# A change to a kernel

A Trainium2 kernel in raw Bass. Each change is traced through the code before it is run; then its result is given, and at the end why.

## The inputs

From the reference program:

~~~python
kernel_name = 'mk_adj_resnorm_d2_adj_r2_12ec9a'
~~~

The reference program's inputs, by name, type and shape:

~~~text
x: float32 [4096, 128]
adj: float32 [4096, 4096]
L0_gnn_gcn_w: float32 [128, 128]
L0_gnn_gcn_b: float32 [128]
L0_gnn_ln_g: float32 [128]
L0_gnn_ln_b: float32 [128]
L0_gnn_w_in: float32 [128, 512]
L0_gnn_conv_w: float32 [256, 4]
L0_gnn_conv_b: float32 [256]
L0_gnn_w_xp: float32 [256, 40]
L0_gnn_w_dt: float32 [8, 256]
L0_gnn_b_dt: float32 [256]
L0_gnn_A_log: float32 [256, 16]
L0_gnn_D_skip: float32 [256]
L0_gnn_w_out: float32 [256, 128]
L1_gnn_x2: float32 [4096, 128]
L1_gnn_eps1: float32 [1]
L1_gnn_eps2: float32 [1]
L1_gnn_W1: float32 [3, 128, 128]
L1_gnn_b1: float32 [3, 128]
L1_gnn_W2: float32 [3, 128, 128]
L1_gnn_b2: float32 [3, 128]
L1_gnn_Wm: float32 [128, 256]
L1_gnn_bm: float32 [128]
~~~

## The kernel

This version passes the check below. Parts that the changes do not touch are left out, as marked.

~~~python
import concourse.bass as bass
from concourse import mybir
from contextlib import ExitStack
F32 = mybir.dt.float32
ALU = mybir.AluOpType
ACT = mybir.ActivationFunctionType
P = 128
N = 4096
D = 128
T = 512
NC = N // T
JT = T // P
G = 2
Q = 32
S = 16
R = 8
KC = 4
HALO = KC - 1
L = 3
NBLK = N // T
RING = 4
SLOTS = 4
SLOTS_C = 3
AHEAD = 2
KEEP = 5
EPS = 1e-5
PIECES = 2
STAGES = 4
MOVES_0 = 2
WARM, WARM_W = 2, 256
LOG_EXP = "natural_log_exp_and_others"
ROW_B = 16
ROW_DT = (0, 64)
XP = 64
XP_ROWS = 16 + 2 * S
PACK = {}
_at = 0
for _n, _w in (("gcn_w", D), ("w_in", 4 * P), ("w_xp", G * (R + 2 * S)), ("w_out", G * D),
               ("W1", L * D), ("W2", L * D), ("Wm", 2 * D),
               ("ln_g", 1), ("ln_b", 1), ("conv_w", G * KC), ("conv_b", G),
               ("D_skip", G), ("A_log", G * S), ("b1", L), ("b2", L)):
    PACK[_n] = (_at, _at + _w)
    _at += _w
PACK_W = _at
def row(what, n, columns):
    return [(what, n, m) for m in columns]
ALL = range(NBLK)
ONE, X, X2, X1, DOUBLE = ("x", "x2"), ("x",), ("x2",), ("x1",), ("x2", "x1")
def mixed(*lists):
    return [b for q in range(max(len(p) for p in lists)) for p in lists for b in p[q:q + 1]]
RAMP = row(X, 0, ALL)
FILL_BLOCKS = row(X, 1, ALL)
FILL = {"gcn": 10, "in_x": 7, "x_proj": 3, "dt": 12}
CHUNK_BLOCKS = [
    [(("x2", "x"), 2, 0)] + row(ONE, 2, ALL[1:]) + row(ONE, 3, ALL[:2]),
    row(ONE, 3, ALL[2:]) + row(ONE, 4, ALL[:4]),
    row(ONE, 4, ALL[4:]) + row(X, 5, ALL) + row(X1, 2, (0, 1)) + row(X, 6, (0,)) + row(X1, 3, (0, 1)),
    row(X, 6, (1,)) + row(X1, 4, (0, 1)) + mixed(row(X, 6, ALL[2:]), row(X2, 0, ALL[3:])) + row(DOUBLE, 0, ALL[:3]),
    row(X, 7, (0,)) + row(DOUBLE, 1, (0, 1)) + mixed(row(X, 7, ALL[1:]), row(X2, 1, ALL[4:])) + row(DOUBLE, 1, (2, 3)),
    row(DOUBLE, 5, ALL[:4]) + row(X2, 5, (5, 6)) + row(DOUBLE, 5, (4,)) + row(X2, 5, (7,))
    + row(X1, 2, (2, 3, 4)) + row(X1, 4, (2, 3, 4)) + row(X1, 3, (2, 3, 4)),
    row(DOUBLE, 6, (0,)) + row(X1, 7, (0, 1)) + row(DOUBLE, 6, ALL[1:5]) + row(X2, 6, (6, 7)) + row(DOUBLE, 6, (5,))
    + row(X1, 0, (3, 4, 5)) + row(X1, 1, (4, 5)),
    row(X2, 7, (0, 1)) + row(DOUBLE, 7, ALL[2:6]) + row(X2, 7, (7,)) + row(DOUBLE, 7, (6,))
    + row(X1, 2, (5, 6)) + row(X1, 3, (5, 6)) + row(X1, 4, (5, 6)),
]
AFTER_BLOCKS = row(X1, 0, (6,)) + row(X1, 1, (6,)) + row(X1, 6, (6,)) + row(X1, 5, (5, 6))
TAIL_BLOCKS = [b for n in range(NC) for b in row(X1, n, (NC - 1,))]
X2_ROWS = (2, 3, 4, 0, 1, 5, 6, 7)
X1_FIRST = (0, 1, 5, 6)
SUMS = [("two", 2, (0, 1)), ("two", 3, (0, 1)),
        ("two", 4, (0, 1)), ("two", 0, (0, 1, 2)),
        ("two", 1, (0, 1)), ("two", 1, (2, 3)),
        ("x", 5, (0, 1, 2, 3, 4)), ("x", 2, (2, 3, 4)), ("two", 4, (2, 3, 4)), ("x", 3, (2, 3, 4)),
        ("two", 7, (0, 1)), ("x", 6, (0, 1, 2, 3, 4, 5)), ("two", 0, (3, 4, 5)), ("x", 1, (4, 5)),
        ("x", 7, (2, 3, 4, 5, 6)), ("two", 2, (5, 6)), ("x", 3, (5, 6)), ("two", 4, (5, 6)),
        ("x", 0, (6,)), ("x2", 1, (6,)), ("two", 6, (6,)), ("x", 5, (5, 6))]
SUMS += [(("x2", "x")[n % 2], n, (NC - 1,)) for n in range(NC)]
BANK = [bank for bank, _, _ in SUMS]
LOADS = RAMP + FILL_BLOCKS
FIRST = []
for _blocks in CHUNK_BLOCKS:
    FIRST.append(len(LOADS))
    LOADS = LOADS + _blocks
AFTER_AT = len(LOADS)
LOADS = LOADS + AFTER_BLOCKS
TAIL_AT = len(LOADS)
LOADS = LOADS + TAIL_BLOCKS
assert sorted((part, n, m) for what, n, m in LOADS for part in what) == sorted(
    (part, n, m) for part in ("x", "x1", "x2") for n in range(NC) for m in range(NBLK))
def chunk_blocks(c):
    return CHUNK_BLOCKS[c]
def block_steps(blk):
    return [(part, jt) for part in blk[0] for jt in range(JT)]
def blocks_with(part, n):
    return [i for i, blk in enumerate(LOADS) if part in blk[0] and blk[1] == n]
FIRST_OF = {(part, n): blocks_with(part, n)[0] for part in ("x", "x2") for n in range(NC)}
LAST_OF = {(part, n): blocks_with(part, n)[-1] for part in ("x", "x2") for n in range(NC)}
X2_DOUBLE = [n for n in X2_ROWS if LOADS[LAST_OF["x2", n]][0] == DOUBLE]
SUM_OF = {i: next(q for q, (_, n, ms) in enumerate(SUMS) if blk[1] == n and blk[2] in ms)
          for i, blk in enumerate(LOADS) if "x1" in blk[0]}
OPENS = [min(i for i in SUM_OF if SUM_OF[i] == q) for q in range(len(SUMS))]
CLOSES = [max(i for i in SUM_OF if SUM_OF[i] == q) for q in range(len(SUMS))]
assert CLOSES == sorted(CLOSES)
def sum_before(no):
    return max([q for q in range(no) if BANK[q] == BANK[no]], default=-1)
def origin(c):
    return 4
def mlps(c):
    if c == 0:
        return []
    if c < NC - 1:
        return [(c - 1, (25, 27, 29, 31))]
    return [(6, (6, 9, 12, 15)), (7, (22, 24, 26, 28))]
def chain_steps(c):
    table = {}
    def put(unit, half, name, n):
        table.setdefault((unit, half), []).append((name, n))
# ... lines 119 to 129 left out
COST = {"z": 2, "out": 2, "in_x": 2}
# ... lines 131 to 143 left out
    done, at, units = 0.0, 0, []
# ... lines 145 to 157 left out
BLOCKS = [spread_blocks(c) for c in range(NC)]
def unit_of(i, q):
    return next(((c, u) for c in range(NC) for u in range(S) for h in range(2)
                 for b, lo, hi in BLOCKS[c][u][h] if b == i and lo <= q < hi), None)
UNIT_OF = {i: unit_of(i, len(block_steps(LOADS[i])) - 1) for i in range(FIRST[0], FIRST[-1] + len(chunk_blocks(NC - 1)))}
def rows_complete(n, part):
    i = LAST_OF[part, n]
    return unit_of(i, block_steps(LOADS[i]).index((part, JT - 1)))
FIRST_SUM = [q for q, (_, n, _) in enumerate(SUMS) if all(SUMS[p][1] != n for p in range(q))]
def last_two(c, unit):
    return max([q for q, i in enumerate(CLOSES) if BANK[q] == "two" and i in UNIT_OF and UNIT_OF[i] < (c, unit)],
               default=-1)
def sums_here(c, unit):
    before = (c, unit - 1) if unit else (c - 1, S - 1)
    return [no for no, i in enumerate(CLOSES) if UNIT_OF.get(i) == before]
for _no, _i in enumerate(OPENS):
    if BANK[_no] == "two" and _i in UNIT_OF:
        _c, _u = unit_of(_i, block_steps(LOADS[_i]).index(("x1", 0)))
        assert UNIT_OF[CLOSES[_no]][0] == _c and (_c, _u) >= (_c, 1)
        assert _c == NC - 1 or UNIT_OF[CLOSES[_no]][1] < origin(_c) + 2 or _u > origin(_c) + 5
def two_layer_graph_kernel(nc, blocks, x_d, x2_d, pack_d, w_dt_d, eps1_d, eps2_d, bm_d, gb_d, rows_d, out_d):
    ctx = ExitStack()
    with ctx:
        def sb(name, shape, dt=F32):
            return ctx.enter_context(nc.sbuf_tensor(name, shape, dt))
        def pb(name, shape=(P, T)):
            return ctx.enter_context(nc.psum_tensor(name, list(shape), F32))
        def sem(name):
            return ctx.enter_context(nc.semaphore(name))
        x_s = sb("x_s", [P, N // P, D])
        x2_s = sb("x2_s", [P, N // P, D])
# ... lines 189 to 202 left out
        ax2 = sb("ax2", [P, 2, T])
# ... lines 204 to 208 left out
        x1 = sb("x1", [P, KEEP, JT, D])
# ... lines 210 to 216 left out
        A = sb("A", [P, G, S])
# ... lines 218 to 229 left out
        def w(name):
            return pack[:, PACK[name][0]:PACK[name][1]]
# ... lines 232 to 243 left out
        p_x2 = pb("p_x2")
# ... lines 245 to 250 left out
        bm_tiles = bm[:, :].rearrange("p (t n) -> p t n", t=1).to_broadcast([P, JT, D])
        def both(row):
            return row.rearrange("p (g t) -> p g t", g=1).to_broadcast([P, G, T])
        s_pack, s_wdt, s_consts_in = sem("s_pack"), sem("s_wdt"), sem("s_consts_in")
        s_xs = [sem(f"s_xs{i}") for i in range(NBLK)]
        s_x2s = [sem(f"s_x2s{i}") for i in range(NBLK)]
        s_zero, s_A, s_idle = sem("s_zero"), sem("s_A"), sem("s_idle")
        s_wx3, s_scales, s_one_row = (sem(n) for n in ("s_wx3", "s_scales", "s_one_row"))
        s_bxzp, s_win, s_bias = (sem(n) for n in ("s_bxzp", "s_win", "s_bias"))
        s_tile = [sem(f"s_tile{i}") for i in range(PIECES * JT)]
        s_blk = [sem(f"s_blk{i}") for i in range(RING)]
        s_blk_used = sem("s_blk_used")
        s_rows, s_dA = sem("s_rows"), sem("s_dA")
        s_spread = [sem(f"s_spread{i}") for i in range(SLOTS)]
        s_spread_C = [sem(f"s_spread_C{i}") for i in range(SLOTS_C)]
        s_bmul, s_scan, s_cmul = sem("s_bmul"), sem("s_scan"), sem("s_cmul")
        s_state, s_acc = sem("s_state"), sem("s_acc")
        s_px, s_px2, s_ax, s_ax2 = (sem(n) for n in ("s_px", "s_px2", "s_ax", "s_ax2"))
        s_sum_first, s_pick, s_row_0, s_h0, s_gcn, s_gb, s_relu, s_hst, s_hrs, s_norm, s_turn, s_h = (sem(n) for n in (
            "s_sum_first", "s_pick", "s_row_0", "s_h0", "s_gcn", "s_gb", "s_relu", "s_hst", "s_hrs", "s_norm", "s_turn", "s_h"))
        s_xc, s_halo, s_xcopy, s_xcv, s_tap, s_conv, s_u = (sem(n) for n in (
            "s_xc", "s_halo", "s_xcopy", "s_xcv", "s_tap", "s_conv", "s_u"))
        s_z, s_zcopy, s_gate = sem("s_z"), sem("s_zcopy"), sem("s_gate")
        s_dbcp, s_xpart, s_xsum, s_dbc = (sem(n) for n in ("s_dbcp", "s_xpart", "s_xsum", "s_dbc"))
        s_dtp, s_abs, s_sp, s_dtsum, s_dt, s_dtu, s_yinit = (sem(n) for n in (
            "s_dtp", "s_abs", "s_sp", "s_dtsum", "s_dt", "s_dtu", "s_yinit"))
        s_ysum, s_yg, s_o, s_r, s_stats, s_rv, s_shift, s_x1 = (sem(n) for n in (
            "s_ysum", "s_yg", "s_o", "s_r", "s_stats", "s_rv", "s_shift", "s_x1"))
        s_mm2, s_mr2, s_res0, s_res1, s_two_add = (sem(n) for n in ("s_mm2", "s_mr2", "s_res0", "s_res1", "s_two_add"))
        s_l, s_f, s_mg, s_fr, s_fst, s_fv, s_fin, s_fin_dve = (sem(n) for n in (
            "s_l", "s_f", "s_mg", "s_fr", "s_fst", "s_fv", "s_fin", "s_fin_dve"))
        s_out = [sem(f"s_out{i}") for i in range(STAGES)]
        def wait(eng, s, value):
            if value > 0:
                eng.wait_ge(s, value)
        def filled(i):
            return s_blk[i % RING], 16 * (i // RING + (i % RING >= PIECES))
        def sum_bank(no):
            return {"two": p_two, "x": p_x, "x2": p_x2}[BANK[no]]
        def stage(k):
            return dtu[:, k % STAGES // 2, k % 2, :].rearrange("p (t n) -> p t n", t=JT)
        def last_r(k):
            return prod[:, k % 4 // 2, k % 2, :].rearrange("p (t n) -> p t n", t=JT)
        def fcount(k, l):
            done = 0
            for t in range(NC + 5):
                for ll in (2, 1, 0):
                    kk = t - 1 - ll
                    if 0 <= kk < NC:
                        done += 1
                        if (kk, ll) == (k, l):
                            return done
            return 0
        def normalise(eng, k, tiles, part, s_done):
            if k >= STAGES:
                eng.wait_ge(s_out[k % STAGES], 16 * (k // STAGES))
            eng.wait_ge(s_fv, 2 * part + 2)
            for q in tiles:
                last = eng.tensor_scalar(stage(k)[:, q, :], last_r(k)[:, q, :], mv[:, k % 4, q, 0:1],
                                         rstd[:, k % 4, q:q + 1], ALU.subtract, ALU.mult)
            last.then_inc(s_done, 1)
        def end_parts(k):
            if not 0 <= k < NC:
                return []
            if k < NC - 1:
                return [(k, slice(0, JT))]
            return [(k, slice(0, JT // 2)), (k + 1, slice(JT // 2, JT))]
        def sums_of_y(i):
            return (S - 1) * (i // S) + min(i % S + 1, S - 1) if i >= 0 else 0
        pick = x1[0:XP_ROWS, 0, 0, :]
        def layer_bank(l):
            return (p_dA[0][:, :], p_dA[1][:, :], p_h[:, 0, :])[l]
        def merge_bank(part):
            return (p_h[:, 1, :], p_m[:, :])[part % 2].rearrange("p (t n) -> p t n", t=JT)
        block = ctx.enter_context(nc.Block())
        @block.sync
        def _(sp_):
            def load(i):
                _, n, m = LOADS[i]
                wait(sp_, s_blk_used, i - RING + 1)
                sp_.dma_start(ring[:, i % RING, :, :], blocks[n, m]).then_inc(s_blk[i % RING], 16)
            for i in range(PIECES):
                for jt in range(JT):
                    sp_.dma_start(ring[:, i, jt, :], blocks[0, i, :, jt]).then_inc(s_tile[JT * i + jt], 16)
            for k in range(PIECES, NBLK):
                load(k)
            for row in ROW_DT:
                sp_.dma_start(w_dt[row:row + R + 1, :], w_dt_d).then_inc(s_wdt, 16)
            sp_.dma_start(scale1[:, :], eps1_d).then_inc(s_consts_in, 16)
            sp_.dma_start(scale2[:, :], eps2_d).then_inc(s_consts_in, 16)
            sp_.dma_start(bm[:, :], bm_d).then_inc(s_consts_in, 16)
            sp_.dma_start(gb[:, :], gb_d).then_inc(s_consts_in, 16)
            for k in range(NBLK):
                load(NBLK + k)
                sp_.dma_start(x2_s[:, JT * k:JT * (k + 1), :], x2_d[k]).then_inc(s_x2s[k], 16)
            for i in range(2 * NBLK, len(LOADS)):
                load(i)
            for k in range(NC - 1):
                if k < NC - 2:
                    sp_.wait_ge(s_fin, k + 1)
                else:
                    sp_.wait_ge(s_fin_dve, 1)
                sp_.dma_start(out_d[k], stage(k)).then_inc(s_out[k % STAGES], 16)
            k = NC - 1
            for h, s_done, value in ((0, s_fin, NC - 1), (1, s_fin_dve, 2)):
                tiles = slice(h * JT // 2, (h + 1) * JT // 2)
                sp_.wait_ge(s_done, value)
                sp_.dma_start(out_d[k][:, tiles, :], stage(k)[:, tiles, :]).then_inc(s_out[k % STAGES], 16)
            for q in range(STAGES):
                sp_.wait_ge(s_out[q], 16 * (NC // STAGES + (q == k % STAGES)))
        @block.tensor
        def _(pe):
            def first(i, part, jt):
                _, n, m = LOADS[i]
                bank, tiles, s_taken, taken = ((p_x, x_s, s_ax, n) if part == "x" else
                                               (p_x2, x2_s, s_ax2, X2_ROWS.index(n)))
                opens = jt == 0 and i == FIRST_OF[part, n]
                closes = jt == JT - 1 and i == LAST_OF[part, n]
                if opens:
                    wait(pe, s_taken, taken)
                if part == "x2" and jt == 0 and i < FIRST[1]:
                    pe.wait_ge(s_x2s[m], 16)
                return pe.matmul(bank[:, :], tiles[:, JT * m + jt, :], ring[:, i % RING, jt, :],
                                 start=opens, stop=closes)
            def sum_taken(no):
                if no in FIRST_SUM:
                    pe.wait_ge(s_sum_first, FIRST_SUM.index(no) + 1)
                elif no >= 0:
                    pe.wait_ge(s_two_add, sum(1 for q in range(no + 1) if q not in FIRST_SUM))
            def second(i, jt, chunk, unit):
                _, n, m = LOADS[i]
                no = SUM_OF[i]
                opens = jt == 0 and i == OPENS[no]
# ... lines 384 to 386 left out
                if opens:
# ... lines 388 to 390 left out
                    elif BANK[no] == "x2":
                        pe.wait_ge(s_ax2, NC)
                    else:
                        pe.wait_ge(s_zcopy, G * (chunk + 1))
                        if unit > origin(chunk) and chunk + 1 < NC:
                            pe.wait_ge(s_dtu, G * (chunk + 1) + 1)
                return pe.matmul(sum_bank(no)[:, :], x1[:, m % KEEP, jt, :], ring[:, i % RING, jt, :],
                                 start=opens, stop=closes)
            def block_part(i, lo, hi, chunk=NC - 1, unit=S):
                steps = block_steps(LOADS[i])
                if lo == 0 and i >= PIECES:
                    pe.wait_ge(*filled(i))
                for q in range(lo, hi):
                    part, jt = steps[q]
                    last = second(i, jt, chunk, unit) if part == "x1" else first(i, part, jt)
                    if q == len(steps) - 1:
                        last.then_inc(s_blk_used, 1)
                    elif part in ("x", "x2") and jt == JT - 1 and i == LAST_OF[part, LOADS[i][1]]:
                        last.then_inc(s_px if part == "x" else s_px2, 1)
            def adjacency(c, unit, half):
                for i, lo, hi in BLOCKS[c][unit][half]:
                    block_part(i, lo, hi, c, unit)
            def step(name, n):
                if name == "gcn":
# ... lines 415 to 419 left out
                    for t in range(JT):
                        last = pe.matmul(p_m4[:, t, :], ax[:, n % 2, P * t:P * (t + 1)], gcn_w, start=True, stop=True)
                    last.then_inc(s_gcn, 1)
                elif name == "in_x":
                    pe.wait_ge(s_h, n + 1)
                    if n == 0:
                        pe.wait_ge(s_h0, 1)
                        pe.wait_ge(s_win, 1)
                    pe.matmul(p_m[:, :], w_in[:, 0:P], hr[:, :], start=True, stop=True).then_inc(s_xc, 1)
# ... lines 429 to 461 left out
                elif name == "mlp0":
                    pe.wait_ge(s_ax2, n + 1)
                    if n < 6:
                        pe.wait_ge(s_dtu, G * (n + 3))
                    elif n == 6:
                        pe.wait_ge(s_r, NC - 1)
                    else:
                        pe.wait_ge(s_res0, n)
                    pe.matmul(p_m[:, :], W2[:, 0, :], ax2[:, n % 2, :], start=True, stop=True).then_inc(s_mm2, 1)
                elif name in ("mlp1", "mlp2"):
                    l = int(name[3])
                    pe.wait_ge(s_mr2, L * n + l)
                    pe.matmul(p_m[:, :], W2[:, l, :], mb[:, (l - 1) % 2, :], start=True, stop=True).then_inc(s_mm2, 1)
                elif name == "mlp3":
                    pe.wait_ge(s_mr2, L * n + L)
                    for t in range(JT):
                        last = pe.matmul(p_m4[:, t, :], mb[:, 0, P * t:P * (t + 1)], Wm[:, 1, :],
                                         start=True, stop=True)
                    last.then_inc(s_mm2, 1)
            pe.wait_ge(s_idle, 1)
            for _ in range(WARM):
                pe.matmul(p_m[:, 0:WARM_W], sq[:, 0:P], sq[:, 0:WARM_W], start=True, stop=True)
            for k in range(NBLK):
                if k:
                    pe.wait_ge(s_xs[k], 16)
                if k < PIECES:
                    for jt in range(JT):
                        pe.wait_ge(s_tile[JT * k + jt], 32 if k == 0 and jt < 2 else 16)
                        block_part(k, jt, jt + 1)
                else:
                    block_part(k, 0, JT)
            pe.wait_ge(s_pack, 16)
            for q in range(2 * G):
                last = pe.matmul(p_h[:, 1, q:q + 1], w_in[:, P * q:P * (q + 1)], w("ln_b"), start=True, stop=True)
            last.then_inc(s_bxzp, 1)
            pe.wait_ge(s_wx3, 1)
            pe.wait_ge(s_wdt, 32)
            tile = 0
            for name in ("gcn", "in_x", "x_proj", "dt"):
                step(name, 0)
                if name == "dt":
                    pe.wait_ge(s_pick, 2)
                    pe.matmul(p_h[:, 0, :], pick, dbc[0:XP_ROWS, :], start=True, stop=True).then_inc(s_row_0, 1)
                for _ in range(FILL.get(name, 0)):
                    block_part(NBLK + tile // JT, tile % JT, tile % JT + 1)
# ... lines 507 to 543 left out
        def _(act):
            def decay(c, unit):
                i = S * c + unit
                if unit == 0:
                    act.wait_ge(s_dt, G * (c + 1))
                for g in range(G):
                    wait(act, s_scan, G * (i - 1) + g + 1)
                    act.activation(p_dA[g][:, :], dt_[:, c % 2, g, :], ACT.Exp,
                                   scale=A[:, g, unit:unit + 1]).then_inc(s_dA, 1)
            def spread_row(i):
                c, unit = i // S, i % S
                if unit == 0 or i == 1:
                    act.wait_ge(s_rows, 16 * (c + 1))
                wait(act, s_bmul, i - SLOTS + 1)
                q = (i - 1) % SLOTS
                act.dma_start(spread[:, q, :],
                              rows_d[c % 2, unit:unit + 1, :].to_broadcast([P, T])).then_inc(s_spread[q], 16)
            def spread_row_C(i):
                c, unit = i // S, i % S
                if unit == 0:
                    act.wait_ge(s_rows, 16 * (c + 1))
                wait(act, s_cmul, i - SLOTS_C + 1)
                act.dma_start(spread_C[:, i % SLOTS_C, :], rows_d[c % 2, S + unit:S + unit + 1, :].to_broadcast([P, T])
                              ).then_inc(s_spread_C[i % SLOTS_C], 16)
            def take_x(n):
                if LOADS[LAST_OF["x", n]][0] == ONE:
                    act.wait_ge(s_px, n - 1)
                else:
                    act.wait_ge(s_blk_used, LAST_OF["x", n] + 1)
                wait(act, s_gcn, n - 1)
                act.activation(ax[:, n % 2, :], p_x[:, :], ACT.Copy).then_inc(s_ax, 1)
            def take_x2(n):
                q = X2_ROWS.index(n)
                if LOADS[LAST_OF["x2", n]][0][-1] == "x2":
                    act.wait_ge(s_blk_used, LAST_OF["x2", n] + 1)
                else:
                    act.wait_ge(s_px2, 1 + X2_DOUBLE.index(n))
                wait(act, s_mm2, 4 * (q - 2) + 1)
                act.activation(ax2[:, q % 2, :], p_x2[:, :], ACT.Copy).then_inc(s_ax2, 1)
            def step(name, n):
                b = n % 2
                if name == "norm":
                    act.wait_ge(s_hst, 2 * n + 2)
                    act.activation(rstd[:, 2 + b, :], mv[:, 2 + b, :, 1], ACT.Ln, bias=eps_t[:, :]).then_inc(s_hrs, 1)
                    act.wait_ge(s_hrs, 4 * n + 1)
                    act.activation(rstd[:, 2 + b, :], rstd[:, 2 + b, :], ACT.Exp, scale=-0.5).then_inc(s_hrs, 1)
                    act.wait_ge(s_hrs, 4 * n + 2)
                    act.activation(nrstd_h[:, :], rstd[:, 2 + b, :], ACT.Copy, scale=-1.0).then_inc(s_hrs, 1)
                    act.wait_ge(s_hrs, 4 * n + 3)
                    for t in range(JT):
                        last = act.activation(shift_h[:, t:t + 1], mv[:, 2 + b, t, 0:1], ACT.Copy,
# ... lines 595 to 665 left out
                elif name == "x1":
# ... lines 667 to 678 left out
                    if n >= KEEP:
                        act.wait_ge(s_blk_used, max(i for i in SUM_OF if LOADS[i][2] == n - KEEP) + 1)
                        act.wait_ge(s_res1, n - KEEP + 1)
                    for t in range(JT):
                        last = act.activation(x1[:, n % KEEP, t, :], r4[:, t, :], ACT.Identity,
                                              bias=shift[:, t:t + 1], scale=rstd[:, b, t:t + 1])
                    last.then_inc(s_x1, 1)
                elif name in ("mlp0", "mlp1", "mlp2"):
                    l = int(name[3])
                    act.wait_ge(s_mm2, 4 * n + l + 1)
                    act.activation(mb[:, l % 2, :], p_m[:, :], ACT.Relu, bias=b2[:, l:l + 1],
                                   scale=scale2[:, :] if l == 0 else 1.0).then_inc(s_mr2, 1)
            def steps_of(c):
                table = {}
                def put(unit, name, n):
                    table.setdefault(unit, []).append((name, n))
# ... lines 695 to 705 left out
                    put(o - 1, "norm", c + 1)
                    put(o, "moves", c + 1)
                    put(o + 2, "in_x", c + 1)
                    put(o + 3, "silu", c + 1)
                    put(o + 3, "silu_gate", c)
                    put(o + 3, "log_exp", c)
                    put(o + 4, "x_part", c + 1)
                    put(o + 5, "rows", c + 1)
                    put(o + 6, "softplus", c + 1)
                    put(o + 7, "dt_copy", c + 1)
                    put(o + 7, "y_init", c + 1)
                return table
            act.dma_start(x_s[:, 0, :], x_d[0, :, 0]).then_inc(s_tile[0], 16)
            act.dma_start(x_s[:, 1:JT, :], x_d[0, :, 1:JT]).then_inc(s_tile[1], 16)
            for k in range(1, NBLK):
                if k == 2:
                    act.wait_ge(s_tile[1], 32)
                elif k in (3, 4):
                    act.wait_ge(s_tile[3 * k - 7], 16)
                elif k > 4:
                    act.wait_ge(*filled(k - 3))
                act.dma_start(x_s[:, JT * k:JT * (k + 1), :], x_d[k]).then_inc(s_xs[k], 16)
            act.dma_start(pack[:, :], pack_d).then_inc(s_pack, 16)
            act.preload_act_table_set(LOG_EXP)
            act.wait_ge(s_pack, 16)
            act.activation(A[:, :, :], w("A_log").rearrange("p (g s) -> p g s", g=G), ACT.Exp).then_inc(s_A, 1)
            act.wait_ge(s_A, 1)
            act.activation(A[:, :, :], A[:, :, :], ACT.Copy, scale=-1.0).then_inc(s_A, 1)
            take_x(0)
            for name in ("norm", "moves", "in_x", "silu", "log_exp", "x_part", "rows", "softplus", "dt_copy", "y_init"):
                step(name, 0)
                if name == "norm":
                    act.wait_ge(s_scales, 1)
                if name == "softplus":
                    for i in range(1, AHEAD + 1):
# ... lines 741 to 747 left out
            for c in range(NC):
                table = steps_of(c)
                for unit in range(S):
# ... lines 751 to 760 left out
                        take_x(1)
                    for no in sums_here(c, unit):
                        if no in FIRST_SUM:
                            n = SUMS[no][1]
                            act.wait_ge(s_blk_used, CLOSES[no] + 1)
                            act.activation(acc2[:, T * n:T * (n + 1)], sum_bank(no)[:, :],
                                           ACT.Copy).then_inc(s_sum_first, 1)
                    for name, n in table.get(unit, ()):
                        step(name, n)
                    for n in range(NC):
                        if n >= 2 and rows_complete(n, "x") == (c, unit):
                            take_x(n)
                        if rows_complete(n, "x2") == (c, unit):
                            take_x2(n)
            step("x1", NC - 1)
            for t in range(NC + 5):
                for l, dst in ((2, sq[:, :]), (1, ax[:, 1, :]), (0, hr[:, :])):
                    k = t - 1 - l
                    if 0 <= k < NC:
                        act.wait_ge(s_l, fcount(k, l))
                        if l == 2:
                            wait(act, s_mg, k)
                        act.activation(dst, layer_bank(l), ACT.Relu, bias=b1[:, l:l + 1],
                                       scale=scale1[:, :] if l == 0 else 1.0).then_inc(s_f, 1)
                k = t - 4
                for part, tiles in end_parts(k):
                    b = k % 4
                    act.wait_ge(s_fst, 2 * part + 2)
                    act.activation(rstd[:, b, tiles], mv[:, b, tiles, 1], ACT.Ln, bias=eps_t[:, :]).then_inc(s_fv, 1)
                    act.wait_ge(s_fv, 2 * part + 1)
                    act.activation(rstd[:, b, tiles], rstd[:, b, tiles], ACT.Exp, scale=-0.5).then_inc(s_fv, 1)
        @block.vector
        def _(dve):
            def scans(c, unit):
                i = S * c + unit
                dve.wait_ge(s_bmul, i + 1)
                wait(dve, s_cmul, i)
                if unit == 0:
                    wait(dve, s_ysum, c)
                wait(dve, s_state, min(i, S * (NC - 1)))
                for g in range(G):
                    dve.wait_ge(s_dA, G * i + g + 1)
                    first = 0.0 if c == 0 else state[:, unit, g:g + 1]
                    dve.tensor_tensor_scan(p_h[:, g, :], p_dA[g][:, :], bh[:, i % 3, g, :], first,
                                           ALU.mult, ALU.add).then_inc(s_scan, 1)
            def times_C(c, unit):
                i = S * c + unit
# ... lines 808 to 823 left out
                if c < NC - 1:
                    dve.tensor_tensor(y[:, b, :, :], p_h[:, :, :], y[:, b, :, :], ALU.add).then_inc(s_ysum, 1)
                    return
                dve.tensor_tensor(p_h[:, :, :], p_h[:, :, :], y[:, b, :, :], ALU.add).then_inc(s_ysum, 1)
                dve.wait_ge(s_ysum, c + 1)
                dve.wait_ge(s_gate, c + 1)
                dve.tensor_tensor(y[:, b, :, :], p_h[:, :, :], gate[:, :, :], ALU.mult).then_inc(s_yg, 1)
            def taps(n, g):
                bank = (p_m, p_two)[g]
                dve.wait_ge(s_xcv, G * n + g + 1)
                for k in range(KC - 1):
                    if k:
                        dve.wait_ge(s_tap, (KC - 2) * (G * n + g) + k)
                    dve.scalar_tensor_tensor(out=bank[:, :], in0=xcv[:, g, k:k + T], scalar=conv_w[:, g, k:k + 1],
                                             in1=bank[:, :], op0=ALU.mult, op1=ALU.add
                                             ).then_inc(s_tap if k < KC - 2 else s_conv, 1)
            def add_sum(no):
                if no in FIRST_SUM:
                    return
                n = SUMS[no][1]
                dve.wait_ge(s_sum_first, 1 + next(q for q, first in enumerate(FIRST_SUM) if SUMS[first][1] == n))
                dve.wait_ge(s_blk_used, CLOSES[no] + 1)
                dve.tensor_tensor(acc2[:, T * n:T * (n + 1)], sum_bank(no)[:, :], acc2[:, T * n:T * (n + 1)],
                                  ALU.add).then_inc(s_two_add, 1)
            def statistics(src, s_st, n):
                for t in range(JT):
                    last = dve.bn_stats(bn6[:, t, :], src[:, t, :])
                last.then_inc(s_st, 1)
                dve.wait_ge(s_st, 2 * n + 1)
            def aggregate(s_st, b):
                for t in range(JT):
                    last = dve.bn_aggr(mv[:, b, t, :], bn6[:, t, :])
                return last
            def step(name, n):
                b = n % 2
                if name == "stats":
                    dve.wait_ge(s_gcn, n + 1)
                    dve.scalar_tensor_tensor(out=p_m4, in0=gb_tiles, scalar=-1.0, in1=p_m4,
                                             op0=ALU.mult, op1=ALU.max).then_inc(s_gb, 1)
                    dve.wait_ge(s_gb, n + 1)
                    dve.tensor_tensor(sq4, p_m4, gb_tiles, ALU.add).then_inc(s_relu, 1)
                    dve.wait_ge(s_relu, n + 1)
                    for t in range(JT):
                        last = dve.bn_stats(bn6[:, t, :], sq4[:, t, :])
                    last.then_inc(s_hst, 1)
                    dve.wait_ge(s_hst, 2 * n + 1)
                    for t in range(JT):
                        last = dve.bn_aggr(mv[:, 2 + b, t, :], bn6[:, t, :])
                    last.then_inc(s_hst, 1)
                elif name == "turn":
                    dve.wait_ge(s_norm, n + 1)
                    wait(dve, s_h, n)
                    dve.transpose(turned[:, :, :].rearrange("p t n -> p (t n)"), sq[:, :]).then_inc(s_turn, 1)
                elif name == "moves":
                    dve.wait_ge(s_turn, n + 1)
                    for q in range(MOVES_0, P // Q):
                        for r in range(P // Q):
                            last = dve.tensor_copy(hr4[Q * r:Q * (r + 1), :, Q * q:Q * (q + 1)],
                                                   turned[Q * q:Q * (q + 1), :, Q * r:Q * (r + 1)])
                    last.then_inc(s_h0, 1)
                elif name in ("taps0", "taps1"):
                    taps(n, int(name[4]))
                elif name == "x_sum":
# ... lines 887 to 892 left out
                    dve.scalar_tensor_tensor(out=dbc[0:XP_ROWS, :], in0=p_m[0:XP_ROWS, :], scalar=one_row[0:XP_ROWS, :],
                                             in1=sq[0:XP_ROWS, :], op0=ALU.add, op1=ALU.add).then_inc(s_xsum, 1)
                elif name == "dt_sum":
                    dve.wait_ge(s_sp, n + 1)
                    for g, bank in ((1, p_two), (0, p_m)):
                        dve.scalar_tensor_tensor(out=bank[:, :], in0=bank[:, :], scalar=0.0, in1=dt_[:, b, g, :],
                                                 op0=ALU.max, op1=ALU.add).then_inc(s_dtsum, 1)
                elif name == "dtu":
                    dve.wait_ge(s_u, G * (n + 1))
                    for q, (g, bank) in enumerate(((1, p_two), (0, p_m))):
                        dve.wait_ge(s_dt, G * n + q + 1)
                        dve.tensor_tensor(dtu[:, b, g, :], bank[:, :], u[:, g, :], ALU.mult).then_inc(s_dtu, 1)
                elif name == "out":
                    dve.wait_ge(s_o, n + 1)
                    wait(dve, s_dtp, G * min(n + 1, NC))
                    dve.tensor_tensor(r4, p_m4, x_s[:, JT * n:JT * (n + 1), :], ALU.add).then_inc(s_r, 1)
                    dve.wait_ge(s_r, n + 1)
                    statistics(r4, s_stats, n)
                    aggregate(s_stats, b).then_inc(s_stats, 1)
                elif name == "mlp3":
                    rows = X2_ROWS[n]
                    tiles = resid[:, JT * rows:JT * (rows + 1), :]
                    dve.wait_ge(s_mm2, 4 * n + 4)
                    if rows in X1_FIRST:
                        dve.wait_ge(s_res1, rows + 1)
                        dve.tensor_tensor(tiles, p_m4, tiles, ALU.add).then_inc(s_res0, 1)
                    else:
                        dve.tensor_tensor(tiles, p_m4, bm_tiles, ALU.add).then_inc(s_res0, 1)
            def steps_of(c):
                table = {}
                def put(unit, place, name, n):
                    table.setdefault((unit, place), []).append((name, n))
                if c:
                    put(2, 0, "out", c - 1)
                for q, halves in mlps(c):
                    unit = halves[L] // 2
                    put(min(unit + 1, S - 1), int(unit == S - 1), "mlp3", q)
                if c + 1 < NC:
                    o = origin(c)
                    put(o - 1, 0, "stats", c + 1)
                    put(o, 0, "turn", c + 1)
                    put(o + 3, 0, "taps0", c + 1)
                    put(o + 3, 1, "taps1", c + 1)
                    put(o + 5, 0, "x_sum", c + 1)
                    put(o + 7, 0, "dt_sum", c + 1)
                    put(o + 7, 1, "dtu", c + 1)
                return table
            dve.memset(sq[:, :], 0.0).then_inc(s_idle, 1)
            dve.memset(eps_t[:, :], EPS)
            dve.wait_ge(s_pack, 16)
            dve.wait_ge(s_bxzp, 1)
            dve.tensor_scalar(w_in, w_in, w("ln_g"), None, ALU.mult).then_inc(s_win, 1)
            dve.tensor_copy(b_xz[:, :], p_h[:, 1, 0:2 * G]).then_inc(s_bias, 1)
            dve.wait_ge(s_bias, 1)
            for g in range(G):
                last = dve.scalar_tensor_tensor(out=b_cv[:, g:g + 1], in0=b_xz[:, g:g + 1],
                                                scalar=conv_w[:, g, HALO:KC], in1=conv_b[:, g:g + 1],
                                                op0=ALU.mult, op1=ALU.add)
            last.then_inc(s_bias, 1)
            dve.wait_ge(s_consts_in, 64)
            dve.tensor_scalar(scale1[:, :], scale1[:, :], 1.0, 1.0, ALU.add, ALU.add)
            dve.tensor_scalar(scale2[:, :], scale2[:, :], 1.0, 1.0, ALU.add, ALU.add).then_inc(s_scales, 1)
            for name in ("stats", "turn", "moves", "taps0", "taps1", "x_sum", "dt_sum", "dtu"):
                step(name, 0)
            dve.wait_ge(s_row_0, 1)
            dve.wait_ge(s_dtu, G)
            for g in range(G):
# ... lines 960 to 980 left out
            tiles = resid[:, JT * (NC - 1):JT * NC, :]
            dve.tensor_tensor(tiles, tiles, x1[:, (NC - 1) % KEEP, :, :], ALU.add).then_inc(s_res1, 1)
            for t in range(NC + 4):
                if t < NC:
                    add_sum(SUM_OF[TAIL_AT + t])
                k = t - 4
                for part, tiles in end_parts(k):
                    wait(dve, s_fin, k - 3)
                    dve.wait_ge(s_res1, NC if k == NC - 1 else k + 1)
                    dve.wait_ge(s_mg, part + 1)
                    dve.tensor_tensor(last_r(k)[:, tiles, :], merge_bank(part)[:, tiles, :],
                                      resid[:, JT * k:JT * (k + 1), :][:, tiles, :], ALU.add).then_inc(s_fr, 1)
                    dve.wait_ge(s_fr, part + 1)
                    for q in range(JT)[tiles]:
# ... lines 995 to 1003 left out
        def _(pool):
            def times_B(i):
                c, unit = i // S, i % S
                if unit == 0:
                    pool.wait_ge(s_dtu, G * (c + 1))
                wait(pool, s_scan, G * (i - 2))
                q = (i - 1) % SLOTS
                pool.wait_ge(s_spread[q], 16 * ((i - 1) // SLOTS + 1))
                pool.tensor_tensor(bh[:, i % 3, :, :], both(spread[:, q, :]), dtu[:, c % 2, :, :],
                                   ALU.mult).then_inc(s_bmul, 1)
            def add_product(i):
                c, unit = i // S, i % S
                if unit == 0:
                    pool.wait_ge(s_yinit, G * (c + 1))
                pool.wait_ge(s_cmul, i + 1)
                wait(pool, s_acc, sums_of_y(i - 1))
                pool.tensor_tensor(y[:, c % 2, :, :], y[:, c % 2, :, :], prod[:, i % 2, :, :],
                                   ALU.add).then_inc(s_acc, 1)
            def step(name, n):
                if name == "gate_y":
                    pool.wait_ge(s_ysum, n + 1)
                    pool.wait_ge(s_gate, n + 1)
                    pool.tensor_tensor(y[:, n % 2, :, :], y[:, n % 2, :, :], gate[:, :, :], ALU.mult).then_inc(s_yg, 1)
                elif name == "resid":
                    pool.wait_ge(s_x1, n + 1)
                    tiles = resid[:, JT * n:JT * (n + 1), :]
                    if n in X1_FIRST:
                        pool.wait_ge(s_consts_in, 64)
                        pool.tensor_tensor(tiles, bm_tiles, x1[:, n % KEEP, :, :], ALU.add).then_inc(s_res1, 1)
                    else:
                        pool.wait_ge(s_res0, X2_ROWS.index(n) + 1)
                        pool.tensor_tensor(tiles, tiles, x1[:, n % KEEP, :, :], ALU.add).then_inc(s_res1, 1)
            pool.memset(xcv[:, :, 0:HALO], 0.0)
            pool.memset(one_row[:, :], 0.0)
# ... lines 1038 to 1066 left out
def kernel(**inputs):
# ... lines 1068 to 1071 left out
    def rows(m):
        m = m.reshape(m.shape[0], -1)
        return m.reshape(-1, P, m.shape[1]).transpose(1, 0, 2).reshape(P, -1)
# ... lines 1075 to 1082 left out
    x, x2 = (a[n].reshape(NC, JT, P, D).transpose(0, 2, 1, 3) for n in ("x", "x2"))
# ... lines 1084 to 1092 left out
    d = {k: nc.dram_tensor(k, v.shape, F32, kind="ExternalInput").ap() for k, v in arrays.items()}
    out = nc.dram_tensor("out_tiles", (NC, P, JT, D), F32, kind="ExternalOutput").ap()
    def spread(ap):
        return ap.rearrange("(a n) -> a n", a=1).to_broadcast([P, ap.shape[0]])
    rows_d = nc.dram_tensor("bc_rows", (2, 2 * S, T), F32, kind="Internal").ap()
# ... lines 1098 to 1103 left out
~~~

## The check

Each version is built for the chip and then run in the instruction-level simulator with its race detector on. The run must end, and the outputs must be finite and agree with the reference within bounds. A version can fail by a data race, a semaphore race, a deadlock, NaN or inf, wrong values, a read of memory that it has not written, or a refusal by the build. The simulator fills memory that was never written with NaN and refuses most reads of bytes that still belong to an earlier tile.

## Change 1, to the kernel above

~~~diff
--- before.py
+++ after.py
@@ -24,7 +24,8 @@
 AHEAD = 2
 KEEP = 5
 EPS = 1e-5
-PIECES = 2
+PIECES = 1
+BOTH = 2
 STAGES = 4
 MOVES_0 = 2
 WARM, WARM_W = 2, 256
@@ -48,17 +49,18 @@
 ONE, X, X2, X1, DOUBLE = ("x", "x2"), ("x",), ("x2",), ("x1",), ("x2", "x1")
 def mixed(*lists):
     return [b for q in range(max(len(p) for p in lists)) for p in lists for b in p[q:q + 1]]
-RAMP = row(X, 0, ALL)
+RAMP = row(ONE, 0, ALL[:BOTH]) + row(X, 0, ALL[BOTH:])
 FILL_BLOCKS = row(X, 1, ALL)
 FILL = {"gcn": 10, "in_x": 7, "x_proj": 3, "dt": 12}
 CHUNK_BLOCKS = [
     [(("x2", "x"), 2, 0)] + row(ONE, 2, ALL[1:]) + row(ONE, 3, ALL[:2]),
     row(ONE, 3, ALL[2:]) + row(ONE, 4, ALL[:4]),
     row(ONE, 4, ALL[4:]) + row(X, 5, ALL) + row(X1, 2, (0, 1)) + row(X, 6, (0,)) + row(X1, 3, (0, 1)),
-    row(X, 6, (1,)) + row(X1, 4, (0, 1)) + mixed(row(X, 6, ALL[2:]), row(X2, 0, ALL[3:])) + row(DOUBLE, 0, ALL[:3]),
+    row(X, 6, (1,)) + row(X1, 4, (0, 1)) + mixed(row(X, 6, ALL[2:]), row(X2, 0, ALL[3:])) + row(DOUBLE, 0, (2,))
+    + row(X1, 0, (0, 1)),
     row(X, 7, (0,)) + row(DOUBLE, 1, (0, 1)) + mixed(row(X, 7, ALL[1:]), row(X2, 1, ALL[4:])) + row(DOUBLE, 1, (2, 3)),
-    row(DOUBLE, 5, ALL[:4]) + row(X2, 5, (5, 6)) + row(DOUBLE, 5, (4,)) + row(X2, 5, (7,))
-    + row(X1, 2, (2, 3, 4)) + row(X1, 4, (2, 3, 4)) + row(X1, 3, (2, 3, 4)),
+    row(DOUBLE, 5, ALL[:5]) + row(X2, 5, (5,)) + row(X1, 2, (2, 3, 4)) + row(X2, 5, (6, 7))
+    + row(X1, 3, (2, 3, 4)) + row(X1, 4, (2, 3, 4)),
     row(DOUBLE, 6, (0,)) + row(X1, 7, (0, 1)) + row(DOUBLE, 6, ALL[1:5]) + row(X2, 6, (6, 7)) + row(DOUBLE, 6, (5,))
     + row(X1, 0, (3, 4, 5)) + row(X1, 1, (4, 5)),
     row(X2, 7, (0, 1)) + row(DOUBLE, 7, ALL[2:6]) + row(X2, 7, (7,)) + row(DOUBLE, 7, (6,))
@@ -71,7 +73,7 @@
 SUMS = [("two", 2, (0, 1)), ("two", 3, (0, 1)),
         ("two", 4, (0, 1)), ("two", 0, (0, 1, 2)),
         ("two", 1, (0, 1)), ("two", 1, (2, 3)),
-        ("x", 5, (0, 1, 2, 3, 4)), ("x", 2, (2, 3, 4)), ("two", 4, (2, 3, 4)), ("x", 3, (2, 3, 4)),
+        ("x", 5, (0, 1, 2, 3, 4)), ("x", 2, (2, 3, 4)), ("x", 3, (2, 3, 4)), ("two", 4, (2, 3, 4)),
         ("two", 7, (0, 1)), ("x", 6, (0, 1, 2, 3, 4, 5)), ("two", 0, (3, 4, 5)), ("x", 1, (4, 5)),
         ("x", 7, (2, 3, 4, 5, 6)), ("two", 2, (5, 6)), ("x", 3, (5, 6)), ("two", 4, (5, 6)),
         ("x", 0, (6,)), ("x2", 1, (6,)), ("two", 6, (6,)), ("x", 5, (5, 6))]
@@ -94,7 +96,8 @@
     return [(part, jt) for part in blk[0] for jt in range(JT)]
 def blocks_with(part, n):
     return [i for i, blk in enumerate(LOADS) if part in blk[0] and blk[1] == n]
-FIRST_OF = {(part, n): blocks_with(part, n)[0] for part in ("x", "x2") for n in range(NC)}
+FIRST_OF = {(part, n): blocks_with(part, n)[BOTH if (part, n) == ("x2", 0) else 0]
+            for part in ("x", "x2") for n in range(NC)}
 LAST_OF = {(part, n): blocks_with(part, n)[-1] for part in ("x", "x2") for n in range(NC)}
 X2_DOUBLE = [n for n in X2_ROWS if LOADS[LAST_OF["x2", n]][0] == DOUBLE]
 SUM_OF = {i: next(q for q, (_, n, ms) in enumerate(SUMS) if blk[1] == n and blk[2] in ms)
@@ -266,8 +269,8 @@
         s_bmul, s_scan, s_cmul = sem("s_bmul"), sem("s_scan"), sem("s_cmul")
         s_state, s_acc = sem("s_state"), sem("s_acc")
         s_px, s_px2, s_ax, s_ax2 = (sem(n) for n in ("s_px", "s_px2", "s_ax", "s_ax2"))
-        s_sum_first, s_pick, s_row_0, s_h0, s_gcn, s_gb, s_relu, s_hst, s_hrs, s_norm, s_turn, s_h = (sem(n) for n in (
-            "s_sum_first", "s_pick", "s_row_0", "s_h0", "s_gcn", "s_gb", "s_relu", "s_hst", "s_hrs", "s_norm", "s_turn", "s_h"))
+        s_sum_first, s_kept, s_pick, s_row_0, s_h0, s_gcn, s_gb, s_relu, s_hst, s_hrs, s_norm, s_turn, s_h = (sem(n) for n in (
+            "s_sum_first", "s_kept", "s_pick", "s_row_0", "s_h0", "s_gcn", "s_gb", "s_relu", "s_hst", "s_hrs", "s_norm", "s_turn", "s_h"))
         s_xc, s_halo, s_xcopy, s_xcv, s_tap, s_conv, s_u = (sem(n) for n in (
             "s_xc", "s_halo", "s_xcopy", "s_xcv", "s_tap", "s_conv", "s_u"))
         s_z, s_zcopy, s_gate = sem("s_z"), sem("s_zcopy"), sem("s_gate")
@@ -318,6 +321,7 @@
         def sums_of_y(i):
             return (S - 1) * (i // S) + min(i % S + 1, S - 1) if i >= 0 else 0
         pick = x1[0:XP_ROWS, 0, 0, :]
+        kept = x1[:, KEEP - 1, :, :].rearrange("p t n -> p (t n)")
         def layer_bank(l):
             return (p_dA[0][:, :], p_dA[1][:, :], p_h[:, 0, :])[l]
         def merge_bank(part):
@@ -342,6 +346,8 @@
             sp_.dma_start(gb[:, :], gb_d).then_inc(s_consts_in, 16)
             for k in range(NBLK):
                 load(NBLK + k)
+                if k < BOTH:
+                    continue
                 sp_.dma_start(x2_s[:, JT * k:JT * (k + 1), :], x2_d[k]).then_inc(s_x2s[k], 16)
             for i in range(2 * NBLK, len(LOADS)):
                 load(i)
@@ -368,7 +374,11 @@
                 closes = jt == JT - 1 and i == LAST_OF[part, n]
                 if opens:
                     wait(pe, s_taken, taken)
-                if part == "x2" and jt == 0 and i < FIRST[1]:
+                    if part == "x2" and taken == 0:
+                        pe.wait_ge(s_kept, 1)
+                if part == "x2" and i < BOTH:
+                    opens, closes = (i, jt) == (0, 0), (i, jt) == (BOTH - 1, JT - 1)
+                if part == "x2" and jt == 0 and PIECES <= i < FIRST[1]:
                     pe.wait_ge(s_x2s[m], 16)
                 return pe.matmul(bank[:, :], tiles[:, JT * m + jt, :], ring[:, i % RING, jt, :],
                                  start=opens, stop=closes)
@@ -481,15 +491,13 @@
             pe.wait_ge(s_idle, 1)
             for _ in range(WARM):
                 pe.matmul(p_m[:, 0:WARM_W], sq[:, 0:P], sq[:, 0:WARM_W], start=True, stop=True)
-            for k in range(NBLK):
-                if k:
-                    pe.wait_ge(s_xs[k], 16)
-                if k < PIECES:
-                    for jt in range(JT):
-                        pe.wait_ge(s_tile[JT * k + jt], 32 if k == 0 and jt < 2 else 16)
-                        block_part(k, jt, jt + 1)
-                else:
-                    block_part(k, 0, JT)
+            for jt in range(JT):
+                pe.wait_ge(s_tile[jt], 48 if jt < 2 else 16)
+                block_part(0, jt, jt + 1)
+                block_part(0, JT + jt, JT + jt + 1)
+            for k in range(1, NBLK):
+                pe.wait_ge(s_xs[k], 16)
+                block_part(k, 0, len(block_steps(LOADS[k])))
             pe.wait_ge(s_pack, 16)
             for q in range(2 * G):
                 last = pe.matmul(p_h[:, 1, q:q + 1], w_in[:, P * q:P * (q + 1)], w("ln_b"), start=True, stop=True)
@@ -715,16 +723,17 @@
                     put(o + 7, "dt_copy", c + 1)
                     put(o + 7, "y_init", c + 1)
                 return table
-            act.dma_start(x_s[:, 0, :], x_d[0, :, 0]).then_inc(s_tile[0], 16)
-            act.dma_start(x_s[:, 1:JT, :], x_d[0, :, 1:JT]).then_inc(s_tile[1], 16)
+            for jt, tiles in ((0, slice(0, 1)), (1, slice(1, JT))):
+                act.dma_start(x_s[:, tiles, :], x_d[0, :, tiles]).then_inc(s_tile[jt], 16)
+                act.dma_start(x2_s[:, tiles, :], x2_d[0, :, tiles]).then_inc(s_tile[jt], 16)
             for k in range(1, NBLK):
-                if k == 2:
-                    act.wait_ge(s_tile[1], 32)
-                elif k in (3, 4):
-                    act.wait_ge(s_tile[3 * k - 7], 16)
-                elif k > 4:
+                if k in (2, 3):
+                    act.wait_ge(s_tile[2 * k - 3], 48 if k == 2 else 16)
+                elif k > 3:
                     act.wait_ge(*filled(k - 3))
                 act.dma_start(x_s[:, JT * k:JT * (k + 1), :], x_d[k]).then_inc(s_xs[k], 16)
+                if k < BOTH:
+                    act.dma_start(x2_s[:, JT * k:JT * (k + 1), :], x2_d[k]).then_inc(s_x2s[k], 16)
             act.dma_start(pack[:, :], pack_d).then_inc(s_pack, 16)
             act.preload_act_table_set(LOG_EXP)
             act.wait_ge(s_pack, 16)
@@ -770,7 +779,7 @@
                     for n in range(NC):
                         if n >= 2 and rows_complete(n, "x") == (c, unit):
                             take_x(n)
-                        if rows_complete(n, "x2") == (c, unit):
+                        if n and rows_complete(n, "x2") == (c, unit):
                             take_x2(n)
             step("x1", NC - 1)
             for t in range(NC + 5):
@@ -909,6 +918,11 @@
                     dve.wait_ge(s_r, n + 1)
                     statistics(r4, s_stats, n)
                     aggregate(s_stats, b).then_inc(s_stats, 1)
+                elif name == "rows_0":
+                    q = X2_ROWS.index(0)
+                    dve.wait_ge(s_px2, 1 + X2_DOUBLE.index(0))
+                    dve.wait_ge(s_mm2, 4 * (q - 2) + 1)
+                    dve.tensor_tensor(ax2[:, q % 2, :], p_x2[:, :], kept, ALU.add).then_inc(s_ax2, 1)
                 elif name == "mlp3":
                     rows = X2_ROWS[n]
                     tiles = resid[:, JT * rows:JT * (rows + 1), :]
@@ -927,6 +941,9 @@
                 for q, halves in mlps(c):
                     unit = halves[L] // 2
                     put(min(unit + 1, S - 1), int(unit == S - 1), "mlp3", q)
+                done = rows_complete(0, "x2")
+                if c == done[0]:
+                    put(done[1] + 1, 0, "rows_0", 0)
                 if c + 1 < NC:
                     o = origin(c)
                     put(o - 1, 0, "stats", c + 1)
@@ -939,6 +956,8 @@
                 return table
             dve.memset(sq[:, :], 0.0).then_inc(s_idle, 1)
             dve.memset(eps_t[:, :], EPS)
+            dve.wait_ge(s_blk_used, BOTH)
+            dve.tensor_copy(kept, p_x2[:, :]).then_inc(s_kept, 1)
             dve.wait_ge(s_pack, 16)
             dve.wait_ge(s_bxzp, 1)
             dve.tensor_scalar(w_in, w_in, w("ln_g"), None, ALU.mult).then_inc(s_win, 1)
~~~

### Trace

1. The hunks, in order.
 - Constants: `PIECES` goes from 2 to 1, and `BOTH = 2` is new.
 - `RAMP`: blocks 0 and 1 become `ONE` (x and x2 of row 0). Chunk 3 loses `DOUBLE` for row 0, m 0 and 1, and gains two `X1` blocks. Chunk 5 is reordered.
 - `SUMS`: entries 8 and 9 swap.
 - `FIRST_OF["x2", 0]` skips the two ramp blocks.
 - New semaphore `s_kept`, and new view `kept` over `x1` slot 4.
 - SP: skips the `x2_s` load for k < 2.
 - PE `first`: a wait on `s_kept`, an override of start/stop for i < 2, and a changed guard on `s_x2s[m]`.
 - PE ramp loop: rewritten around `s_tile` 48/16.
 - ACT start: x2 tiles of block 0 go on `s_tile`, block 1 on `s_x2s[1]`; the pacing waits change.
 - ACT main loop: `take_x2(0)` is dropped. DVE: `rows_0` is added, with a copy `p_x2` to `kept` at the start.

2. Block tables. RAMP is 0..7, FILL is 8..15, so `FIRST[0]` = 16. Chunk 0 has 1+7+2 = 10 blocks (16..25), so `FIRST[1]` = 26. Chunk 1 has 6+4 = 10 (26..35), chunk 2 has 4+8+2+1+2 = 17 (36..52), chunk 3 has 1+2+11+1+2 = 17 (53..69). Row 0 of x2 is covered by m 0,1 (ramp), 3..7 (57, 59, 61, 63, 65) and 2 (67). Row 0 of x1 is covered by 2 (67), 0 and 1 (68, 69), then 3..7 later. The coverage assert holds. For chunk 5 the closes follow x 5, x 2, x 3, two 4, which is the new `SUMS` order, so `CLOSES == sorted(CLOSES)` holds there.

3. Ring and load counts with `PIECES = 1`. Block 0 arrives in four pieces on `s_tile`; SP loads from block 1. `filled(1)` is `s_blk[1]`, 16*(0+1) = 16; `filled(4)` is `s_blk[0]`, 16*(1+0) = 16, and block 4 is the first load on that semaphore; `filled(5)` is 32, the second on `s_blk[1]`. These agree.

4. `s_tile`. Index 0 receives the ring piece, `x_s` tile 0 and `x2_s` tile 0: 48. Index 1 receives the ring piece, `x_s` tiles 1..3 and `x2_s` tiles 1..3: 48. Indices 2 and 3 receive 16. PE waits `48 if jt < 2 else 16`, in each case the whole amount, so no partial count is taken for a landed DMA. ACT's pacing waits are `s_tile[1]` 48 at k=2, `s_tile[3]` 16 at k=3, and `filled(k - 3)` from k=4 on, starting with `filled(1)`. All can be reached.

5. Block 0 on PE. Steps are x 0..3 then x2 0..3. The loop issues step jt, then step 4+jt; q = 7 is the last call and increments `s_blk_used`. The override gives start at (0, 0) and stop at (1, 3), so `p_x2` accumulates both blocks. Block 1 waits `filled(1)`, `s_xs[1]`, and, since 1 <= 1 < 26, `s_x2s[1]` at 16, which ACT's `if k < BOTH:` DMA at k=1 supplies.

6. Does DVE read a finished `p_x2`? `dve.wait_ge(s_blk_used, BOTH)` asks for 2, and block 1's increment is on its x2 jt 3 matmul. Matmuls complete in order, so the bank is complete. No printed matmul of blocks 2..15 writes `p_x2`. The next writer is row 2's opening matmul, which has `if part == "x2" and taken == 0: pe.wait_ge(s_kept, 1)`; `X2_ROWS.index(2)` is 0. Overwriting the sum before the copy is therefore excluded.

7. The next x2 matmul after the ramp is block 16, `(("x2", "x"), 2, 0)`: n = 2, m = 0. Which loads back its waits? In `first(16, "x2", 0)` the guard is `if part == "x2" and jt == 0 and PIECES <= i < FIRST[1]: pe.wait_ge(s_x2s[m], 16)`. With i = 16, 1 <= 16 < 26 is true, so PE waits for `s_x2s[0]` to reach 16.

8. Who increments `s_x2s[0]`? SP's loop now reads `if k < BOTH: continue` ahead of `.then_inc(s_x2s[k], 16)`, so SP serves k = 2..7 only. ACT's loop is `for k in range(1, NBLK)` with `if k < BOTH`, so it serves k = 1 only. The m = 0 tiles arrive through `act.dma_start(x2_s[:, tiles, :], x2_d[0, :, tiles]).then_inc(s_tile[jt], 16)`, on `s_tile[0]` and `s_tile[1]`. No printed line increments `s_x2s[0]`. The diff touches no other line carrying that semaphore, and the earlier version's SP load of k = 0 was its producer. The semaphore stays at 0.

9. Does the wait really get issued? Block 16 opens chunk 0's work. `adjacency` calls `block_part`, which sends part "x2" to `first`; `block_steps` puts ("x2", 0) first. The placement in `spread_blocks` is left out, but each placed block passes through that call. Block 24 (`ONE`, 3, 0) would carry the same wait.

10. What follows the stop? PE halts at block 16, so `s_blk_used` cannot reach 17. SP's `load(20)` waits for 20-4+1 = 17 and stops. ACT and DVE wait for PE products of chunk 0, and nothing else raises `s_x2s[0]`. Every engine stalls.

11. Remaining places, briefly. `s_ax2` now has increments from ACT and DVE. Row 0 opens at block 57 after `wait(pe, s_ax2, 3)`, and row 1 opens after 4, so the order of increments is chained. `kept` occupies x1 slot 4, whose x1(4) write falls after mlp q = 3 has consumed `ax2` in chunk 4; left-out lines may hold other uses of that slot. In `rows_0` one input is PSUM and one is SBUF, which is legal. X2_DOUBLE is still [0, 1, 6, 7], so the `s_px2` value 1 suits row 0. The unit `done[1] + 1` depends on the left-out `spread_blocks`. The printed parts of all of these come after the stop or are sound.

12. Weighing. The unmet wait on `s_x2s[0]` does not depend on timing: block 16 needs 16 and gets 0 on every schedule. The ramp, the copy to `kept` and the DMA counts before it close with no race found. The forecast is a hang early in chunk 0, with PE on `s_x2s[0]`.

Verdict before the run: it deadlocks (chance of passing: 3 in 100).

### Result

The version deadlocked.

~~~text
DeadlockException: Deadlock detected!
simulate(): machine quiescent with 46 timeline(s) still parked — deadlock:
  core 0 I-104: parked on SemWait { wait: SyncWait { sync_type: semaphore, id: 136, ant_name: Some("s_blk_used"), wait_mode: sem_ge_imm, wait_value: Some(17), wait_reg: None }, receive_overhead_ns: 0 }
  core 0 I-2019: parked on SemWait { wait: SyncWait { sync_type: semaphore, id: 175, ant_name: Some("s_z"), wait_mode: sem_ge_imm, wait_value: Some(1), wait_reg: None }, receive_overhead_ns: 8 }
  core 0 I-4023: parked on SemWait { wait: SyncWait { sync_type: semaphore, id: 138, ant_name: Some("s_dA"), wait_mode: sem_ge_imm, wait_value: Some(5), wait_reg: None }, receive_overhead_ns: 7 }
  core 0 I-508: parked on SemWait { wait: SyncWait { sync_type: semaphore, id: 111, ant_name: Some("s_x2s0"), wait_mode: sem_ge_imm, wait_value: Some(16), wait_reg: None }, receive_overhead_ns: 29 }
[cut]
~~~

## Trying a fix

Steps 7 and 8 found it: I-508 is parked on `s_x2s0` at 16, and I-104 on `s_blk_used` at 17 is `load(20)`. The guard must select by m: tiles of m 0 already landed under the `s_tile` waits.

~~~diff
--- before.py
+++ after.py
@@ -379,5 +379,5 @@
                 if part == "x2" and i < BOTH:
                     opens, closes = (i, jt) == (0, 0), (i, jt) == (BOTH - 1, JT - 1)
-                if part == "x2" and jt == 0 and PIECES <= i < FIRST[1]:
+                if part == "x2" and jt == 0 and m >= PIECES and i < FIRST[1]:
                     pe.wait_ge(s_x2s[m], 16)
                 return pe.matmul(bank[:, :], tiles[:, JT * m + jt, :], ring[:, i % RING, jt, :],
~~~

Blocks 0, 16 and 24 no longer wait on `s_x2s[0]`; PE has already waited for 48 on `s_tile[0]` and `s_tile[1]`, which covers all four tiles of m 0. Blocks with m from 1 to 7 keep a wait that has a producer. What remains is whatever the stop hid: the left-out placement around `rows_0`, the reordered sums of chunk 5, and slot 4 of `x1`. Their printed orders close, so a pass is likely. Chance of passing: 88 in 100.

The patched version passed the check.

The run confirms that the guard by `m` removes the stop and that nothing hidden behind it fails the check; the patched version was not run on a chip. It cures the fault and gives up no overlap and no part of the change. "Blocks 0, 16 and 24 no longer wait" is false of block 0: `PIECES <= i` already excluded i = 0. The `rows_0` and slot 4 hunks were not tested alone.

## Why change 1 failed

The rule, from the code and the message, is that a wait needs an increment that reaches it. Before the change SP loaded k = 0 too, so each index of the array had its own producer. A chip would hang too: the Trainium skill's page on debugging hangs names unsatisfiable semaphore waits as a cause (not run).

The trace in hindsight. The forecast was right, by the right cause. Steps 7 and 8 decided it, and the message confirms them along with step 10's 17 for `load(20)`.

Step 10 is false in "ACT and DVE wait for PE products" as regards DVE: the parked value `s_dA` 5 fits `G * i + g + 1` with i = 2 and g = 0 in `scans`, and ACT's `decay` raises `s_dA`. DVE thus likely waits for ACT, which likely waits on `s_z`.

Block 16 passed its `s_kept` wait, so the early copy of step 6 ran. Step 9 (placement of blocks) and step 11 (uses of slot 4, `done[1] + 1`) rested partly on left-out lines; the patched version's pass supports step 11 in the simulator.

To carry over. When a change moves some transfers of a semaphore array to another engine or semaphore, list for each index who still increments it and who still waits. Here index 0 kept a wait, reached through `m` in a later row's block, and lost its only increment.
